# A change to a kernel

A Trainium2 kernel in Tile. Each change is traced through the code before it is run; then its result is given, and at the end why.

## The inputs

From the reference program:

~~~python
kernel_name = 'mk_gnn_ffn_d4_gnn_r32_202eb6'
~~~

The reference program's inputs, by name, type and shape:

~~~text
x: float32 [3125, 256]
src: int32 [50000]
dst: int32 [50000]
L0_gnn_W: float32 [256, 256]
L0_gnn_att_src: float32 [4, 64]
L0_gnn_att_dst: float32 [4, 64]
L0_gnn_bias: float32 [256]
L0_ffn_router_w: float32 [8, 256]
L0_ffn_w1: float32 [8, 256, 256]
L0_ffn_b1: float32 [8, 256]
L0_ffn_w2: float32 [8, 256, 256]
L0_ffn_b2: float32 [8, 256]
L1_gnn_W1: float32 [256, 256]
L1_gnn_a1_src: float32 [4, 64]
L1_gnn_a1_dst: float32 [4, 64]
L1_gnn_W2: float32 [256, 256]
L1_gnn_a2_src: float32 [1, 256]
L1_gnn_a2_dst: float32 [1, 256]
L1_ffn_U_i: float32 [256, 256]
L1_ffn_V_i: float32 [256, 256]
L1_ffn_b_i: float32 [256]
L1_ffn_U_f: float32 [256, 256]
L1_ffn_V_f: float32 [256, 256]
L1_ffn_b_f: float32 [256]
L1_ffn_U_c: float32 [256, 256]
L1_ffn_V_c: float32 [256, 256]
L1_ffn_b_c: float32 [256]
L1_ffn_U_o: float32 [256, 256]
L1_ffn_V_o: float32 [256, 256]
L1_ffn_b_o: float32 [256]
L2_gnn_W1: float32 [256, 256]
L2_gnn_b1: float32 [256]
L2_gnn_W2: float32 [256, 256]
L2_gnn_b2: float32 [256]
L2_gnn_W3: float32 [256, 256]
L2_gnn_b3: float32 [256]
L2_ffn_Wr: float32 [256, 8]
L2_ffn_br: float32 [8]
L2_ffn_ln_g: float32 [8, 256]
L2_ffn_ln_b: float32 [8, 256]
L2_ffn_W1: float32 [8, 256, 1024]
L2_ffn_b1: float32 [8, 1024]
L2_ffn_W2: float32 [8, 1024, 256]
L2_ffn_b2: float32 [8, 256]
L3_gnn_W: float32 [256, 256]
L3_ffn_Wg: float32 [256, 8]
L3_ffn_bg: float32 [8]
L3_ffn_W1: float32 [8, 256, 512]
L3_ffn_b1: float32 [8, 512]
L3_ffn_W2: float32 [8, 512, 256]
L3_ffn_b2: float32 [8, 256]
~~~

## The kernel

This version passes the check below. Parts that the changes do not touch are left out, as marked.

~~~python
from contextlib import ExitStack
import concourse.bass as bass
import concourse.tile as tile
from concourse import mybir
from concourse.ap import dram_disjoint_views
from concourse._compat import with_exitstack
from concourse.masks import make_identity
F32 = mybir.dt.float32
I32 = mybir.dt.int32
BF16 = mybir.dt.bfloat16
FP16 = mybir.dt.float16
AF = mybir.ActivationFunctionType
ALU = mybir.AluOpType
AX = mybir.AxisListType
PSUM = bass.MemoryType.PSUM
DRAM = bass.MemoryType.DRAM
P = 128
N = 3125
NT = 25
NP = NT * P
LAST = N - (NT - 1) * P
D = 256
KD = D // P
NH, HC = 4, 64
E = 8
EP, ET = 125, 400
DUMP = NP * NP
GRP = 5
# ... lines 29 to 35 stand in the diff
PE_ONLY, SP_ONLY = (mybir.EngineType.PE,), (mybir.EngineType.SP,)
GROUPS, CHUNK = 2, 49
ROUNDS = 5
SKIP = 20
TOL = 2.0**-16
# ... lines 41 to 43 left out
def spans(width):
    return [(t, min(width, NT - t)) for t in range(0, NT, width)]
def even_spans(width):
    count = -(-NT // width)
    cuts = [-(-NT * i // count) for i in range(count + 1)]
    return [(a, b - a) for a, b in zip(cuts, cuts[1:])]
class Net:
    def __init__(self, ctx, tc, w, out):
        self.tc, self.nc, self.w, self.out = tc, tc.nc, w, out
        nc = tc.nc
        const = ctx.enter_context(tc.tile_pool(name="const", bufs=1))
        dram = ctx.enter_context(tc.tile_pool(name="dram", bufs=1, space=DRAM))
        self.x = const.tile([P, NT, D], F32, name="x")
        self.ident = const.tile([P, P], F32, name="ident")
        make_identity(nc, self.ident)
        self.ones = const.tile([P, P], F32, name="ones")
# ... lines 60 to 66 stand in the diff
        nc.vector.memset(self.real, 1.0)
        nc.vector.tensor_reduce(self.real[:, NT - 1 :], self.ident[:, 0:LAST], AX.X, ALU.add)
        self.slots = dram.tile([E * EACH, D + 1], F32, name="slots")
        self.results = dram.tile([2 * NP + SLOTS * P, D], F32, name="results")
        self.after = const.tile([P, P], F32, name="after")
        nc.gpsimd.affine_select(
# ... lines 73 to 78 stand in the diff
        self.ctm = self.ct[0:DUMP, :].rearrange("(t p d) o -> p t (d o)", p=P, d=NP)
    def pool(self, ctx, name, bufs, **kw):
        if "space" not in kw:
            kw["reuse_waits"] = "tile"
        return ctx.enter_context(self.tc.tile_pool(name=name, bufs=bufs, **kw))
    def load(self, pool, name, shape, rearrange=None, **kw):
        t = pool.tile(shape, F32, name=name)
        src = self.w[name]
        self.nc.sync.dma_start(t, src.rearrange(rearrange, **kw) if rearrange else src)
        return t
    def load_matrix(self, pool, name, cols):
        return self.load(pool, name, [P, KD, cols], "(k p) o -> p k o", p=P)
# ... lines 91 to 98 left out
        for t0 in range(0, NT - 1, 6):
# ... lines 100 to 104 left out
        whole = min(n, NT - 1 - t0)
# ... lines 106 to 113 left out
        nc, few = self.nc, 5
# ... lines 115 to 140 left out
        pt = psum.tile([P, KD, P], F32, name="tp", padded_shape=[P, 512 // P, P])
# ... lines 142 to 152 left out
    def product(self, ps, xt, wt):
        for k in range(KD):
            self.nc.tensor.matmul(ps, xt[:, k, :], wt[:, k, :], start=(k == 0), stop=(k == KD - 1))
    def edges_by_window(self, ctx, c, keep):
        nc = self.nc
        psum = self.pool(ctx, "tabps", 2, space=PSUM)
        dram = self.pool(ctx, "tabdram", 1, space=DRAM)
# ... lines 160 to 164 left out
        runs = dram.tile([RUNS, 2 * P], I32, name="runs")
# ... lines 166 to 168 left out
        def number(name, pattern, rows=P, to=None, channel=0):
            shape = [rows] + [size for step, size in pattern]
            t = c.tile(shape, F32, name=name)
            nc.gpsimd.iota(
                t, pattern=pattern, base=0, channel_multiplier=channel,
                allow_small_or_imprecise_dtypes=True,
            )
            if to is None:
                return t
            short = to.tile(shape, FP16, name=name + "s")
            nc.vector.tensor_copy(short, t)
# ... lines 180 to 185 stand in the diff
        self.ones16 = keep.tile([P, 1], BF16, name="ones16")
        nc.vector.memset(self.ones16, 1.0)
        pickf = c.tile([EP, ET // PICK], F32, name="pickf")
        nc.vector.tensor_copy(pickf, picks)
        three = [EP, 2 * HALF, ET // PICK]
        below = c.tile(three, F32, name="below")
        nc.vector.tensor_tensor(
            below, pickf.unsqueeze(1).to_broadcast(three),
            starts[:EP, :].unsqueeze(2).to_broadcast(three), op=ALU.is_lt,
# ... lines 195 to 223 stand in the diff
                    nc.gpsimd.indirect_dma_start(
                        out=raw[:, i, j * P : (j + 1) * P].rearrange("p e c -> p (e c)"),
# ... lines 226 to 233 stand in the diff
        part = c.tile(sides, I32, name="part")
        low = c.tile(sides, F32, name="low")
        nc.vector.tensor_scalar(part, raw[:, :, :, 0], P - 1, None, op0=ALU.bitwise_and)
        nc.vector.tensor_copy(low, part)
        high = c.tile(sides, F32, name="high")
        nc.vector.tensor_scalar(part, raw[:, :, :, 0], 7, None, op0=ALU.logical_shift_right)
        nc.vector.tensor_copy(high, part)
        rel = c.tile(sides, F32, name="rel")
        nc.vector.tensor_copy(rel, raw[:, :, :, 1])
        for i in range(2):
            nc.vector.tensor_scalar(
                rel[:, i], rel[:, i], base[:, i : i + 1], None, op0=ALU.subtract
            )
        inside = c.tile(sides, F32, name="inside")
        nc.vector.tensor_scalar(inside, rel, 0.0, None, op0=ALU.is_ge)
        nc.vector.scalar_tensor_tensor(
            inside, rel, float(WIN), inside, op0=ALU.is_lt, op1=ALU.mult
        )
        key = c.tile(sides, F32, name="key")
        nc.vector.scalar_tensor_tensor(key, high, float(WIN), rel, op0=ALU.mult, op1=ALU.add)
        for t in (key, rel):
            nc.vector.scalar_tensor_tensor(t, t, 1.0, inside, op0=ALU.add, op1=ALU.mult)
            nc.vector.tensor_scalar(t, t, -1.0, None, op0=ALU.add)
        turned = []
        for name, of in (("relt", rel), ("lowt", low), ("keyt", key)):
            to = keep.tile([P, 2 * HALF, TILES], FP16, name=name)
            for i in range(2):
                pt = psum.tile([P, 512], F32, name="tabp")
                for j in range(TILES):
                    nc.tensor.transpose(
                        pt[:, j * HALF : (j + 1) * HALF], of[:, i, j * P : (j + 1) * P],
                        self.ident[:HALF, :HALF],
                    )
                nc.scalar.copy(
                    to[:, i * HALF : (i + 1) * HALF, :],
                    pt[:, : TILES * HALF].rearrange("p (j w) -> p w j", w=HALF),
                )
            turned.append(to)
        self.relt, self.lowt, self.keyt = turned
    def count_degrees(self, ctx, c):
# ... lines 274 to 278 left out
        nc.vector.tensor_scalar(out, odd, 0.0, float(WIN), op0=ALU.is_ge, op1=ALU.mult)
        nc.vector.tensor_add(odd, odd, out)
        pd = one.tile([P, 512], F32, name="pd")
        quarter = HALF // 10
        four = [P, quarter, 2 * WIN, 2 * TILES]
        pairs = relt.rearrange("p (q two) j -> p q (two j)", two=2)
        def some(q0):
            hot = c.tile(four, BF16, name=f"same{q0 // quarter % 2}")
            nc.vector.tensor_tensor(
                hot, pairs[:, q0 : q0 + quarter].unsqueeze(2).to_broadcast(four),
                self.rows32.unsqueeze(1).to_broadcast(four), op=ALU.is_equal,
            )
            for q in range(q0, q0 + quarter):
                t, r = divmod(q, 4)
                for j in range(2 * TILES):
                    nc.tensor.matmul(
                        pd[r * 32 : (r + 1) * 32, t : t + 1], hot[:, q - q0, :, j], self.ones16,
                        start=(j == 0), stop=(j == 2 * TILES - 1), tile_position=(0, r * 32),
# ... lines 297 to 309 stand in the diff
        for t0, n in spans(4):
            pr = psum.tile([P, 512], F32, name="tp")
            for j in range(n):
                nc.tensor.transpose(
                    pr[:, j * P : (j + 1) * P],
                    col[:, t0 + j : t0 + j + 1].to_broadcast([P, P]), self.ident,
                )
            nc.scalar.copy(to[:, t0 * P : (t0 + n) * P], pr[:, : n * P])
    def table(self, keep):
        nc = self.nc
        with ExitStack() as ctx:
            others = self.count_degrees(ctx, keep)
            acc = self.pool(ctx, "tabacc", 4, space=PSUM)
            lows = self.pool(ctx, "tablow", 2)
            hot = self.pool(ctx, "tabhot", 3)
            out = self.pool(ctx, "tabout", 2)
            keys = NT * WIN
            few, two = 8, 2
# ... lines 328 to 330 left out
                cols = out.tile([P, NT, block * WIN], F32, name="cols")
# ... lines 332 to 382 left out
            before = c.tile([P, P], F32, name="before")
# ... lines 384 to 420 left out
                    first = wk.tile([EP, block], F32, name="first")
                    nc.vector.tensor_scalar(first, prior[:, b], 0.0, None, op0=ALU.is_equal)
                    rel = wk.tile([EP, block], F32, name="rel")
# ... lines 424 to 434 left out
    def degrees(self, ctx, c, wk, di):
        nc = self.nc
        psum = self.pool(ctx, "degpsum", 1, space=PSUM)
        iota = c.tile([P, P], F32, name="iota")
# ... lines 439 to 451 left out
        pd = psum.tile([P, 512], F32, name="pd")
        eight = 8
        for t0 in range(0, ET, eight):
            hot = []
            for part, size in zip(parts, (NT, P)):
                three = [EP, eight, size]
                to = wk.tile(three, BF16, name=f"hot{size}")
                nc.vector.tensor_tensor(
                    to, iota[:EP, :size].unsqueeze(1).to_broadcast(three),
                    part[:, t0 : t0 + eight].unsqueeze(2).to_broadcast(three), op=ALU.is_equal,
                )
                hot.append(to)
            for i in range(eight):
                nc.tensor.matmul(
                    pd[:, :NT], hot[1][:, i, :], hot[0][:, i, :],
# ... lines 467 to 486 stand in the diff
        nc.sync.dma_start(wt[:, :, :D], self.w[name].rearrange("(k p) o -> p k o", p=P))
        for i, a in enumerate(att):
            row = self.load_row(pool, a, D)
            prod = pool.tile([P, KD, nh, D // nh], F32, name=a + "prod")
            nc.vector.tensor_mul(
                prod.rearrange("p k h c -> p k (h c)"), wt[:, :, :D],
                row.unsqueeze(1).to_broadcast([P, KD, D]),
            )
            nc.vector.tensor_reduce(
                wt[:, :, D + i * nh : D + (i + 1) * nh], prod, AX.X, ALU.add
            )
        return wt
    def values(self, psum, xt, wt, hv, t):
        ph = psum.tile([P, 512], F32, name="tp")
        cols = wt.shape[-1]
# ... lines 502 to 509 left out
        pt = psum.tile([P, 512], F32, name="tp")
# ... lines 511 to 515 left out
        pm = psum.tile([P, 512], F32, name="tp")
# ... lines 517 to 524 left out
        source = pool.tile(three, F32, name=name + "source")
        nc.scalar.activation(source, u, AF.Exp, scale=-0.8)
# ... lines 527 to 530 left out
        for t0, n in spans(5):
# ... lines 532 to 539 left out
        wide, two = 4, min(nh, 2)
        cpool = self.pool(ctx, name + "c", 5)
# ... lines 542 to 546 left out
                pq = psum.tile([P, 512], F32, name="tp")
# ... lines 548 to 556 left out
        for i, (t0, n) in enumerate(chunks):
# ... lines 558 to 591 left out
        pc = psum.tile([P, 512], F32, name="tp")
        nc.tensor.matmul(pc[:1, :1], count, self.ones[:, 0:1], start=True, stop=True)
        nc.vector.tensor_copy(self.flags[:, flag : flag + 1], pc[:1, :1])
    def attend4(self, ctx, name, psum, hv, prepared, loops, need, flag, done, ready=None):
# ... lines 596 to 598 left out
        two = self.pool(ctx, name + "two", 2)
        accp = self.pool(ctx, name + "acc", 2, space=PSUM)
        small, source, target = prepared
        dens = one.tile([P, NT, nh], F32, name=name + "dens")
        if loops:
            own = one.tile([P, NT, nh], F32, name=name + "own")
# ... lines 605 to 624 left out
            raw = one.tile([P, 3, 512], F32, name="raw")
# ... lines 626 to 629 left out
                pd = psum.tile([P, 4, P], F32, name="tp")
# ... lines 631 to 641 left out
                pn = psum.tile([P, 512], F32, name="tp")
# ... lines 643 to 670 left out
        two = self.pool(ctx, name + "two", 2)
        accp = self.pool(ctx, name + "acc", 6, space=PSUM)
        small, source, target = self.prepare(one, psum, name, 1, hv)
# ... lines 674 to 676 left out
            return [accp.tile([P, 512], F32, name="acc") for j in range(n)]
# ... lines 678 to 721 left out
                    xn = pw.tile([P, D], F32, name="xn")
                    self.normed(xn, x, stats, t)
                    xts[t] = pw.tile([P, KD, P], F32, name="xt")
# ... lines 725 to 735 left out
            def done(t, num, inv):
                rows = wk.tile([P, NH, HC], F32, name="rows")
                for h in range(NH):
                    nc.scalar.mul(rows[:, h, :], num[:, h, :], inv[:, h : h + 1])
                r = rows.rearrange("p h c -> p (h c)")
                nc.vector.tensor_add(r, r, bias)
                grown = wk.tile([P, D], F32, name="grown")
                nc.scalar.activation(grown, r, AF.Exp)
                nc.scalar.activation(r, r, AF.Relu)
                nc.vector.tensor_add(x[:, t, :], x[:, t, :], r)
                nc.vector.scalar_tensor_tensor(
                    x[:, t, :], grown, 1.0, x[:, t, :], op0=ALU.min, op1=ALU.add
                )
# ... lines 749 to 778 left out
                        xn = pw.tile([P, D], F32, name="xn")
                        self.normed(xn, x, stats, t)
                        xts[t] = pw.tile([P, KD, P], F32, name="xt")
# ... lines 782 to 785 left out
                    rows = wk.tile([P, NH, HC], F32, name="rows")
# ... lines 787 to 797 left out
            def done(t, num, inv):
                nc.vector.scalar_tensor_tensor(
                    x[:, t, :], num, inv, x[:, t, :], op0=ALU.mult, op1=ALU.add
                )
# ... lines 802 to 806 left out
        ph = psum.tile([P, 512], F32, name="tp")
# ... lines 808 to 811 left out
        for a, to in ((att[0], a_src), (att[1], a_dst)):
# ... lines 813 to 822 left out
        wide = 3
        cw = wide * P
        cpool = self.pool(ctx, name + "c", 6)
        one = self.pool(ctx, name + "one", 1)
        two = self.pool(ctx, name + "two", 2)
        accp = self.pool(ctx, name + "acc", 1, space=PSUM)
        psum = self.pool(ctx, name + "ps", 3, space=PSUM)
        for t0, n in spans(wide):
# ... lines 831 to 848 left out
                pt = psum.tile([P, nh, P], F32, name="tp", padded_shape=[P, NH, P])
# ... lines 850 to 864 left out
                    pt = psum.tile([P, 512], F32, name="tp")
# ... lines 866 to 894 left out
            raw = one.tile([HC + 1, NH, cw], F32, name="raw")
# ... lines 896 to 898 left out
                pt = psum.tile([P, NH, HC + 1], F32, name="tp", padded_shape=[P, NH, P])
# ... lines 900 to 907 left out
                rows = two.tile([P, NH, HC], F32, name="rows")
# ... lines 909 to 932 left out
                    xn = pw.tile([P, D], F32, name="xn")
                    self.normed(xn, x, stats, t)
                    xt = pw.tile([P, KD, P], F32, name="xt")
# ... lines 936 to 938 left out
            def done(t, rows):
                r = rows.rearrange("p h c -> p (h c)")
                nc.vector.tensor_add(r, r, bias)
                neg = wk.tile([P, D], F32, name="neg")
                nc.vector.tensor_scalar(neg, r, 0.0, None, op0=ALU.min)
                nc.scalar.activation(neg, neg, AF.Exp)
                nc.vector.tensor_scalar(r, r, 0.0, -1.0, op0=ALU.max, op1=ALU.add)
                nc.vector.tensor_add(r, r, neg)
                nc.vector.tensor_add(x[:, t, :], x[:, t, :], r)
            self.attend(ctx, "gen_g0a", NH, True, hv, scores, done)
    def gnn1_general(self):
        nc, x = self.nc, self.x
        with ExitStack() as ctx:
# ... lines 952 to 956 left out
            with ExitStack() as first:
                c1 = self.pool(first, "gen_g1const1", 1)
                hv1, scores1 = self.layer_tiles(c1, "gen_g1a", NH)
                with ExitStack() as inner:
# ... lines 961 to 966 left out
                    for t in range(NT):
                        xn = pw.tile([P, D], F32, name="xn")
                        self.normed(xn, x, stats, t)
                        xt = pw.tile([P, KD, P], F32, name="xt")
                        self.transposed(psum, xt, xn)
                        self.project(pw, psum, xt, t, wt, att, NH, hv1, scores1)
                psum2 = self.pool(first, "gen_g1ps2", 1, space=PSUM)
                def between(t, rows):
                    r = rows.rearrange("p h c -> p (h c)")
                    nc.vector.tensor_scalar(r, r, 0.0, None, op0=ALU.max)
                    xt = wk.tile([P, KD, P], F32, name="ht")
                    self.transposed(psum2, xt, r)
                    self.project(wk, psum2, xt, t, wt2, att2, 1, hv2, scores2)
                self.attend(first, "gen_g1a", NH, False, hv1, scores1, between)
            def done(t, rows):
                nc.vector.tensor_add(
# ... lines 983 to 1039 stand in the diff
            disc = c.tile([P, NT], F32, name="disc")
            if loops:
                nc.gpsimd.tensor_tensor(disc, self.deg, self.expo, op=ALU.pow)
                dis = other.tile([P, NP], F32, name="dis")
            else:
                experts.open_weights(0)
                experts.open_weights(1)
                some = c.tile([P, NT], F32, name="some")
                nc.vector.tensor_scalar(some, self.deg, -1.0, 0.0, op0=ALU.add, op1=ALU.is_gt)
                nc.vector.tensor_scalar(disc, self.deg, -1.0, 1.0, op0=ALU.add, op1=ALU.max)
                nc.gpsimd.tensor_tensor(disc, disc, self.expo, op=ALU.pow)
# ... lines 1051 to 1057 stand in the diff
                xts[t] = wk.tile([P, KD, P], F32, name="xt")
                if bias is not None:
                    nc.vector.tensor_add(x[:, t, :], x[:, t, :], bias)
                return self.transposed(psum, xts[t], xn)
            def use(t):
# ... lines 1063 to 1074 stand in the diff
                        a = agg[:, f, :w]
# ... lines 1076 to 1086 stand in the diff
                experts.open_weights(0)
            def add(t, acc):
                nc.vector.scalar_tensor_tensor(
                    x[:, t, :], acc, disc[:, t : t + 1], x[:, t, :], op0=ALU.mult, op1=ALU.add
                )
# ... lines 1092 to 1098 stand in the diff
        J = D // Q
        W = NG * J
        G, L = GROUPS, CHUNK
        T = G * R * L
        with ExitStack() as ctx:
            c = self.pool(ctx, name + "const", 1)
            us = self.load(c, "lstm_u", [P, KD, Q, W], "(k p) q g j -> p k q (g j)", p=P)
            vs = self.load(c, "lstm_v", [P, KD, Q, W], "p k q g j -> p k q (g j)")
            bs = c.tile([P, W], F32, name="bs")
            for q in range(Q):
                row = self.w["lstm_b"][:, q].rearrange("o g j -> o (g j)")
# ... lines 1110 to 1139 left out
                    xn = wk.tile([P, D], F32, name="xn")
# ... lines 1141 to 1163 left out
                    first = wk.tile([P, 2, J], F32, name="first")
# ... lines 1165 to 1241 left out
            with ExitStack() as inner:
                hall = self.pool(inner, name + "all", 1).tile([P, KD, NP], F32, name="hall")
                nc.gpsimd.memset(hall[:, :, T:], 0.0)
                for k in range(KD):
                    nc.vector.tensor_scalar(
                        hall[:, k, :T].rearrange("p (b g s) -> p g s b", g=G, s=L),
                        hist[:, :, :, k, :], 0.5, None, op0=ALU.mult,
                    )
                psum = self.pool(inner, name + "outps", 4, space=PSUM)
                for t in range(NT):
                    po = psum.tile([P, 512], F32, name="po")
                    for k in range(KD):
                        nc.tensor.transpose(
                            po[:, k * P : (k + 1) * P], hall[:, k, t * P : (t + 1) * P], self.ident
                        )
                    xs = x[:, t, :].rearrange("p (q k r) -> p k q r", k=KD, r=R)
# ... lines 1258 to 1263 stand in the diff
                 few=2):
        self.net, self.nc, self.tc, self.name, self.hid = net, net.nc, net.tc, name, hid
        self.names = (w1, w2)
        self.own, self.keep, self.weighted, self.store = gain is not None, keep_tokens, weighted, store
        nc = self.nc
        self.ctx, self.few, self.mats = ctx, few, [None, None]
        c = self.c = net.pool(ctx, name + "const", 1)
        self.router = net.load_matrix(c, router, E)
        self.bias = net.load_row(c, bias, E) if bias else None
# ... lines 1273 to 1280 left out
        self.first = c.tile([P, E], F32, name="first")
        self.upto = c.tile([P, E], F32, name="upto")
# ... lines 1283 to 1296 left out
        self.share = c.tile([P, NT, 2], F32, name="share")
# ... lines 1298 to 1305 left out
        for i, (each, base) in enumerate(((FOUR, 0), (P // FOUR, 0), (P // FOUR, P))):
            number = c.tile([P, E], F32, name=f"number{i}")
            nc.gpsimd.iota(
                number, pattern=[[-each, E]], base=base, channel_multiplier=1,
                allow_small_or_imprecise_dtypes=True,
            )
            mine = self.whose[:, i, :]
            nc.vector.tensor_scalar(mine, number, 0.0, None, op0=ALU.is_ge)
            nc.vector.scalar_tensor_tensor(
                mine, number, float(each), mine, op0=ALU.is_lt, op1=ALU.mult
            )
            nc.vector.tensor_mul(number, number, mine)
            nc.vector.tensor_reduce(self.behind[:, i : i + 1], number, AX.X, ALU.add)
        self.earlier = c.tile([P, E, E], F32, name="earlier")
        nc.vector.memset(self.earlier, 0.0)
        for e in range(1, E):
            nc.vector.memset(self.earlier[:, e, 0:e], 1.0)
    def begin(self, ctx):
# ... lines 1324 to 1329 stand in the diff
            pool = self.net.pool(self.ctx, self.name + f"w{which}", 1)
            t = self.mats[which] = pool.tile([P, E * size], F32, name="w")
        for e in range(E):
            nc.sync.dma_start(
                t[:, e * size : (e + 1) * size].rearrange("p (k o) -> p k o", k=size // self.cols(which)),
                self.net.w[self.names[which]][e].rearrange("(k p) o -> p k o", p=P),
            )
    def cols(self, which):
        return D if which else self.hid
    def normalized(self, src, dsts):
        nc, n = self.nc, len(src)
# ... lines 1341 to 1352 left out
    def front(self, psum, t0, n):
        nc, net, wk, x = self.nc, self.net, self.wk, self.net.x
        few = self.few
        ts = slice(t0, t0 + n)
        src = [x[:, t, :] for t in range(t0, t0 + n)]
        got = {}
        def norm():
            rows = got["rows"] = self.big.tile([P, few, 2, D + 1], F32, name="rows")
# ... lines 1361 to 1376 left out
            pl = psum.tile([P, 512], F32, name="tp")
# ... lines 1378 to 1399 left out
            pr = psum.tile([P, 512], F32, name="tp")
# ... lines 1401 to 1420 left out
            nc.vector.tensor_copy(got["rows"][:, :n, :, D], self.rows_to[:, ts, :])
        def clear():
# ... lines 1423 to 1439 left out
                zeros = self.big.tile([P, few, 2, D + 1], F32, name="rows")
# ... lines 1441 to 1444 left out
            for i, (m, size) in enumerate(((FOUR * E, 1), (P, FOUR), (P, FOUR))):
                nc.gpsimd.indirect_dma_start(
                    out=view.rearrange("(b r) d -> b (r d)", r=size),
                    out_offset=bass.IndirectOffsetOnAxis(ap=to[:m, i : i + 1], axis=0),
                    in_=zeros[:m, : size * (D + 1)], in_offset=None,
                )
        def send(j):
            t = t0 + j
            m = P if t < NT - 1 else LAST
            for r in range(2):
                nc.gpsimd.indirect_dma_start(
                    out=net.slot_views[(2 * t + r) % len(net.slot_views)],
                    out_offset=bass.IndirectOffsetOnAxis(ap=self.sloti[:m, t, r : r + 1], axis=0),
# ... lines 1458 to 1464 stand in the diff
        nc = self.nc
        count = pool.tile([P, E], F32, name="count")
        nc.vector.tensor_sub(count, self.upto, self.first)
        whole = pool.tile([P, E], I32, name="whole")
        nc.vector.tensor_scalar(whole, count, float(P - 1), None, op0=ALU.add)
        nc.vector.tensor_scalar(whole, whole, 7, None, op0=ALU.logical_shift_right)
        tiles = pool.tile([P, E], F32, name="tiles")
        nc.vector.tensor_copy(tiles, whole)
# ... lines 1473 to 1477 left out
        number = pool.tile([P, SLOTS], F32, name="number")
        nc.gpsimd.iota(
            number, pattern=[[1, SLOTS]], base=0, channel_multiplier=0,
            allow_small_or_imprecise_dtypes=True,
        )
        experts = pool.tile([P, E], F32, name="experts")
        nc.gpsimd.iota(
            experts, pattern=[[1, E]], base=0, channel_multiplier=0,
# ... lines 1486 to 1502 left out
        left = pool.tile([P, SLOTS], F32, name="left")
# ... lines 1504 to 1508 left out
        nc.vector.tensor_scalar(self.valid, left, self.place, None, op0=ALU.is_gt)
# ... lines 1510 to 1522 left out
        nc.vector.tensor_scalar(start, start, float(P), None, op0=ALU.mult)
# ... lines 1524 to 1544 left out
        share = self.share
# ... lines 1546 to 1556 left out
        nc, net, tc, x = self.nc, self.net, self.tc, self.net.x
        hid = self.hid
        nhc = hid // P
        wide = min(hid, 512)
# ... lines 1561 to 1594 left out
                xt = st["xt"] = wk.tile([P, KD, P], F32, name="xt")
                pt = psum.tile([P, 512], F32, name="tp")
# ... lines 1597 to 1609 left out
                to = st["to"] = wk.tile([P, 1], I32, name="to")
# ... lines 1611 to 1635 left out
                    pt = pst.tile([P, 512], F32, name="pt")
# ... lines 1637 to 1646 left out
                py = psy.tile([P, 512], F32, name="py")
# ... lines 1648 to 1660 left out
                pt = psum.tile([P, 512], F32, name="tp")
# ... lines 1662 to 1664 left out
                pb = psum.tile([P, 512], F32, name="tp")
# ... lines 1666 to 1676 left out
                got = rp.tile([P, 3, 2, D], F32, name="got")
# ... lines 1678 to 1702 left out
def first_experts(net, ctx, name):
    return Experts(
        net, ctx, name, 256, "L0_ffn_router_w", "L0_ffn_w1", "L0_ffn_b1", "L0_ffn_w2",
        "L0_ffn_b2", keep_tokens=True, few=4,
    )
def last_blocks(net, name):
    with ExitStack() as part:
        f2 = Experts(
            net, part, "f2" + name, 1024, "L2_ffn_Wr", "L2_ffn_W1", "L2_ffn_b1", "L2_ffn_W2",
            "L2_ffn_b2", bias="L2_ffn_br", gain="L2_ffn_ln_g", shift="L2_ffn_ln_b",
# ... lines 1713 to 1719 stand in the diff
        f3 = Experts(
# ... lines 1721 to 1727 stand in the diff
    net.zero_table()
    net.build_table()
    with ExitStack() as part:
        f0 = first_experts(net, part, "f0general")
        net.gnn0_general()
        with ExitStack() as ctx:
            psum = net.pool(ctx, "gen_f0ps", 2, space=PSUM)
            f0.begin(ctx)
            for t0, n in spans(4):
# ... lines 1737 to 1745 left out
    net = Net(ctx, tc, w, out)
# ... lines 1747 to 1788 left out
    for part, to in (("U", "lstm_u"), ("V", "lstm_v"), ("b", "lstm_b")):
# ... lines 1790 to 1813 left out
~~~

## The check

Each version is built for the chip and then run in the instruction-level simulator with its race detector on. The run must end, and the outputs must be finite and agree with the reference within bounds. A version can fail by a data race, a semaphore race, a deadlock, NaN or inf, wrong values, a read of memory that it has not written, or a refusal by the build. The simulator fills memory that was never written with NaN and refuses most reads of bytes that still belong to an earlier tile. Tile gives a tile its slot at its first write; tiles of one tag take their slots in the order in which the code first writes them, while other ready work may be reordered; a deadlock over slots is found when the kernel is built.

## Change 1, to the kernel above

~~~diff
--- before.py
+++ after.py
@@ -29,7 +29,12 @@
 WIN, HALF = 16, 100
 CAP, RUN, PICK = 384, 32, 25
 TILES = CAP // P
-RUNS = -(-(EP * ET // RUN + 1 + (TILES - 1) * (P // RUN)) // 16) * 16
+GROUP, MANY = 32, 5
+QUAD = P // GROUP
+APART = 16
+GROUPED = (NT - APART) * QUAD
+BEHIND = 22
+RUNS = -(-(EP * ET // RUN + 1 + (MANY - 1) * (P // RUN)) // 16) * 16
 EACH = NP + P
 FOUR = 4
 SLOTS = (2 * N + E * (P - 1)) // P
@@ -60,7 +65,7 @@
         nc.vector.memset(self.ones, 1.0)
         self.expo = const.tile([P, NT], F32, name="expo")
         nc.vector.memset(self.expo, -0.5)
-        self.flags = const.tile([1, 5], F32, name="flags")
+        self.flags = const.tile([1, 6], F32, name="flags")
         nc.vector.memset(self.flags, 0.0)
         self.deg = const.tile([P, NT], F32, name="deg")
         self.real = const.tile([P, NT], F32, name="real")
@@ -73,6 +78,14 @@
             out=self.after, in_=self.ones, compare_op=ALU.is_gt, fill=0.0, base=0,
             pattern=[[1, P]], channel_multiplier=-1,
         )
+        self.from_ = const.tile([P, GROUPED, MANY], I32, name="from")
+        self.within = const.tile([P, GROUPED, MANY], F32, name="within")
+        self.places = const.tile([P, GROUP], F32, name="places")
+        nc.gpsimd.iota(
+            self.places, pattern=[[1, GROUP]], base=0, channel_multiplier=0,
+            allow_small_or_imprecise_dtypes=True,
+        )
+        self.rows = [dram.tile([NP, D], F32, name=f"rows{i}") for i in range(4)]
         self.ct = dram.tile([DUMP + P, 1], F32, name="ct")
         self.slot_views = dram_disjoint_views(self.slots, 8)
         self.result_views = dram_disjoint_views(self.results, 4)
@@ -180,6 +193,8 @@
             return short
         starts = number("starts", [[WIN, 2 * HALF]])
         base = number("base", [[WIN * HALF, 2]], HALF, channel=WIN)
+        base32 = number("basegroup", [[0, 1]], GROUPED, channel=GROUP)
+        nc.vector.tensor_scalar(base32, base32, float(APART * P), None, op0=ALU.add)
         self.keys3 = number("keys3", [[1, NT * WIN], [0, TILES]], to=keep)
         self.keys6 = number("keys6", [[1, P], [0, 2 * TILES]], to=keep)
         self.rows32 = number("rows32", [[1, 2 * WIN], [0, 2 * TILES]], to=keep)
@@ -195,29 +210,38 @@
         )
         some = c.tile([EP, 2 * HALF], F32, name="some")
         nc.vector.tensor_reduce(some, below, AX.X, ALU.add)
-        row = c.tile([HALF, 2], I32, name="row")
-        first = c.tile([HALF, 2], F32, name="first")
+        row = c.tile([HALF, 3], I32, name="row")
+        first = c.tile([HALF, 3], F32, name="first")
+        nc.vector.memset(first, 0.0)
         ps = psum.tile([P, 512], F32, name="tabp")
         for i in range(2):
             nc.tensor.matmul(
                 ps[:HALF, i : i + 1], some[:, i * HALF : (i + 1) * HALF], self.ones[:EP, 0:1],
                 start=True, stop=True,
             )
-        nc.vector.tensor_scalar(
-            first, ps[:HALF, :2], float(PICK), float(-PICK), op0=ALU.mult, op1=ALU.add
-        )
+        two = GROUP // WIN
+        nc.tensor.matmul(
+            ps[:GROUPED, 2:3], some[:, APART * P // WIN :: two], self.ones[:EP, 0:1],
+            start=True, stop=True,
+        )
+        for m, cut in ((HALF, slice(0, 2)), (GROUPED, slice(2, 3))):
+            nc.vector.tensor_scalar(
+                first[:m, cut], ps[:m, cut], float(PICK), float(-PICK),
+                op0=ALU.mult, op1=ALU.add,
+            )
         nc.vector.tensor_scalar(first, first, 0.0, None, op0=ALU.max)
         nc.vector.tensor_copy(row, first)
         nc.vector.tensor_scalar(row, row, RUN.bit_length() - 1, None, op0=ALU.logical_shift_right)
-        rows = c.tile([HALF, 2, TILES], I32, name="rows")
-        for j in range(TILES):
+        rows = c.tile([HALF, 3, MANY], I32, name="rows")
+        for j in range(MANY):
             nc.vector.tensor_scalar(
                 rows[:, :, j], row, float(j * P // RUN), None, op0=ALU.add
             )
-        return runs, rows, base, psum
-    def edges_by_column(self, c, keep, after, runs, rows, base, psum):
+        return runs, rows, (base, base32), psum
+    def edges_by_column(self, c, keep, after, runs, rows, bases, psum):
         nc = self.nc
         raw = c.tile([HALF, 2, CAP, 2], I32, name="raw")
+        raw32 = c.tile([GROUPED, MANY * P, 2], I32, name="rawgroup")
         with self.tc.issue_after(self.last_pow):
             for i in range(2):
                 for j in range(TILES):
@@ -226,8 +250,45 @@
                         out_offset=None, in_=runs,
                         in_offset=bass.IndirectOffsetOnAxis(ap=rows[:, i, j : j + 1], axis=0),
                     )
+            for j in range(MANY):
+                nc.gpsimd.indirect_dma_start(
+                    out=raw32[:, j * P : (j + 1) * P].rearrange("p e c -> p (e c)"),
+                    out_offset=None, in_=runs,
+                    in_offset=bass.IndirectOffsetOnAxis(
+                        ap=rows[:GROUPED, 2, j : j + 1], axis=0
+                    ),
+                )
         with self.tc.issue_after(after):
-            self.numbers_by_column(c, keep, raw, base, psum)
+            self.numbers_by_column(c, keep, raw, bases[0], psum)
+            self.numbers_by_group(c, keep, raw32, bases[1], psum)
+    def numbers_by_group(self, c, keep, raw, base, psum):
+        nc = self.nc
+        sides = [GROUPED, MANY * P]
+        source = c.tile(sides, F32, name="source")
+        nc.vector.tensor_copy(source, raw[:, :, 0])
+        nc.vector.tensor_scalar(source, source, 0.0, None, op0=ALU.max)
+        rel = c.tile(sides, F32, name="relgroup")
+        nc.vector.tensor_copy(rel, raw[:, :, 1])
+        nc.vector.tensor_scalar(rel, rel, base, None, op0=ALU.subtract)
+        inside = c.tile(sides, F32, name="insidegroup")
+        nc.vector.tensor_scalar(inside, rel, 0.0, None, op0=ALU.is_ge)
+        nc.vector.scalar_tensor_tensor(
+            inside, rel, float(GROUP), inside, op0=ALU.is_lt, op1=ALU.mult
+        )
+        self.found = keep.tile([GROUPED, 1], F32, name="found")
+        nc.vector.tensor_reduce(self.found, inside, AX.X, ALU.add)
+        nc.vector.scalar_tensor_tensor(rel, rel, 1.0, inside, op0=ALU.add, op1=ALU.mult)
+        nc.vector.tensor_scalar(rel, rel, -1.0, None, op0=ALU.add)
+        for of, to in ((source, self.from_), (rel, self.within)):
+            pt = psum.tile([P, 512], F32, name="tabp")
+            for j in range(MANY):
+                nc.tensor.transpose(
+                    pt[:, j * GROUPED : (j + 1) * GROUPED], of[:, j * P : (j + 1) * P],
+                    self.ident[:GROUPED, :GROUPED],
+                )
+            nc.vector.tensor_copy(
+                to, pt[:, : MANY * GROUPED].rearrange("p (j w) -> p w j", w=GROUPED)
+            )
     def numbers_by_column(self, c, keep, raw, base, psum):
         nc = self.nc
         sides = [HALF, 2, CAP]
@@ -297,13 +358,25 @@
                     )
         def sums():
             nc.vector.tensor_scalar(self.deg, pd[:, :NT], 1.0, None, op0=ALU.add)
-            matched = c.tile([P, 1], F32, name="matched")
-            nc.vector.tensor_reduce(matched, pd[:, :NT], AX.X, ALU.add)
+            matched = c.tile([P, 2], F32, name="matched")
+            nc.vector.tensor_reduce(matched[:, 0:1], pd[:, :NT], AX.X, ALU.add)
+            nc.vector.tensor_reduce(matched[:, 1:2], pd[:, APART:NT], AX.X, ALU.add)
             pm = one.tile([P, 512], F32, name="pm")
-            nc.tensor.matmul(pm[:1, :1], matched, self.ones[:, 0:1], start=True, stop=True)
+            for i in range(2):
+                nc.tensor.matmul(
+                    pm[:1, i : i + 1], matched[:, i : i + 1], self.ones[:, 0:1],
+                    start=True, stop=True,
+                )
+            nc.tensor.matmul(
+                pm[:1, 2:3], self.found, self.ones[:GROUPED, 0:1], start=True, stop=True
+            )
             nc.vector.tensor_scalar(
                 self.flags[:, 0:1], pm[:1, :1], -1.0, float(EP * ET), op0=ALU.mult, op1=ALU.add
             )
+            left = self.flags[:, 5:6]
+            nc.vector.tensor_copy(left, pm[:1, 2:3])
+            nc.vector.tensor_sub(left, pm[:1, 1:2], left)
+            nc.vector.tensor_scalar(left, left, 0.0, None, op0=ALU.max)
         return [lambda q0=q0: some(q0) for q0 in range(0, HALF, quarter)] + [sums]
     def on_all_partitions(self, to, col, psum):
         nc = self.nc
@@ -467,20 +540,25 @@
                     start=(t0 + i == 0), stop=(t0 + i == ET - 1),
                 )
         nc.vector.tensor_scalar(self.deg, pd[:, :NT], 1.0, None, op0=ALU.add)
-    def table_columns(self, pool, t0, n, width, loops):
+    def table_columns(self, pool, t0, n, width, loops, few=GRP):
         nc = self.nc
         groups = []
-        for g in range(NT // GRP):
-            c = pool.tile([P, GRP, width], F32, name="c")
+        for s in range(0, NT, few):
+            m = min(few, NT - s)
+            c = pool.tile([P, few * width], F32, name="c").rearrange("p (s d) -> p s d", s=few)
             nc.sync.dma_start(
-                c[:, :, : n * P], self.ctm[:, g * GRP : (g + 1) * GRP, t0 * P : (t0 + n) * P]
+                c[:, :m, : n * P], self.ctm[:, s : s + m, t0 * P : (t0 + n) * P]
             )
             for t in range(t0, t0 + n):
-                if loops and t // GRP == g:
-                    own = c[:, t % GRP, (t - t0) * P : (t - t0 + 1) * P]
+                if loops and s <= t < s + m:
+                    own = c[:, t - s, (t - t0) * P : (t - t0 + 1) * P]
                     nc.vector.tensor_add(own, own, self.ident)
             groups.append(c)
-        return [groups[s // GRP][:, s % GRP, : n * P] for s in range(NT)]
+        return [groups[s // few][:, s % few, : n * P] for s in range(NT)]
+    def put_rows(self, to, src, t0, n):
+        self.nc.scalar.dma_start(
+            to[t0 * P : (t0 + n) * P, :].rearrange("(t p) d -> p t d", p=P), src[:, t0 : t0 + n, :]
+        )
     def attention_weights(self, pool, name, att, nh):
         nc = self.nc
         wt = pool.tile([P, KD, D + 2 * nh], F32, name=name + "x")
@@ -983,57 +1061,74 @@
                     x[:, t, :], x[:, t, :], rows.rearrange("p h c -> p (h c)")
                 )
             self.attend(ctx, "gen_g1b", 1, False, hv2, scores2, done)
-    def convolve(self, cpool, accp, loops, hs, done):
-        nc = self.nc
+    def convolve(self, cpool, accp, loops, hs, done, apart=None):
         wide = 4
-        for t0, n in spans(wide):
+        dense = apart.start if apart else NT
+        step = 0
+        for t0 in range(0, dense, wide):
+            n = min(wide, dense - t0)
             cols = self.table_columns(cpool, t0, n, wide * P, False)
             acc = [accp.tile([P, wide * P], F32, name=f"acc{f}") for f in range(KD)]
             for s in range(NT):
                 for f in range(KD):
                     lhs = hs[:, s, f * P : (f + 1) * P]
-                    nc.tensor.matmul(
+                    self.nc.tensor.matmul(
                         acc[f][:, : n * P], lhs, cols[s], start=(s == 0), stop=(s == NT - 1)
                     )
                     if loops and t0 <= s < t0 + n:
                         cut = slice((s - t0) * P, (s - t0 + 1) * P)
-                        nc.tensor.matmul(
+                        self.nc.tensor.matmul(
                             acc[f][:, cut], lhs, self.ident, start=False, stop=(s == NT - 1),
                             skip_group_check=True,
                         )
+                step += 1
+                if apart:
+                    apart.upto(step / (dense / wide * NT))
             done(t0, n, acc)
-    def convolve_rows(self, cpool, accp, loops, hs, done, ready):
-        nc = self.nc
-        wide = 4
-        for t0, n in spans(wide):
-            cols = self.table_columns(cpool, t0, n, wide * P, False)
-            for t in range(t0, t0 + n):
-                cut = slice((t - t0) * P, (t - t0 + 1) * P)
-                acc = accp.tile([P, wide * P], F32, name=f"acc{t % KD}")
-                for s in range(NT):
+        if apart:
+            apart.upto(2)
+    def convolve_rows(self, cpool, accp, loops, hs, done, ready, apart=None):
+        nc = self.nc
+        wide = 2
+        dense = apart.start if apart else NT
+        step = 0
+        for t0 in range(0, dense, wide):
+            n = min(wide, dense - t0)
+            cols = self.table_columns(cpool, t0, n, wide * P, False, few=4 * GRP // wide)
+            acc = [accp.tile([P, 4 * P], F32, name=f"acc{t}") for t in range(n)]
+            for s in range(NT):
+                for t in range(n):
                     nc.tensor.matmul(
-                        acc[:, :D], cols[s][:, cut], hs[:, s, :],
+                        acc[t][:, :D], cols[s][:, t * P : (t + 1) * P], hs[:, s, :],
                         start=(s == 0), stop=(s == NT - 1 and not loops),
                     )
+                step += 1
+                if apart:
+                    apart.upto(step / (-(-dense // wide) * NT))
+            for t in range(n):
                 if loops:
-                    nc.tensor.matmul(acc[:, :D], self.ident, hs[:, t, :], start=False, stop=True)
-                done(t, acc[:, :D])
-                if t % 2 == 1 or t == NT - 1:
-                    ready(t - t % 2, t % 2 + 1)
-    def gcn(self, name, weights, biases, loops, experts):
+                    nc.tensor.matmul(
+                        acc[t][:, :D], self.ident, hs[:, t0 + t, :], start=False, stop=True
+                    )
+                done(t0 + t, acc[t][:, :D])
+            ready(t0, n)
+        if apart:
+            apart.upto(2)
+    def gcn(self, name, weights, biases, loops, experts, gather=True):
         nc, x = self.nc, self.x
         with ExitStack() as ctx:
             c = self.pool(ctx, name + "const", 1)
             last = self.pool(ctx, name + "hs", 1)
-            wk = self.pool(ctx, name + "work", 4)
-            cpool = self.pool(ctx, name + "c", 5)
+            cpool = self.pool(ctx, name + "c", 3)
             accp = self.pool(ctx, name + "acc", 2, space=PSUM)
-            psum = self.pool(ctx, name + "ps", 4, space=PSUM)
+            psum = self.pool(ctx, name + "ps", 3, space=PSUM)
+            places = Gathered.pools(self, ctx, name) if gather else None
             experts.begin(ctx)
             inner = ctx.enter_context(ExitStack())
+            wk = self.pool(inner, name + "work", 4)
             if len(weights) > 1:
                 other = self.pool(inner, name + "hs2", 1)
-                aggs = self.pool(inner, name + "agg", 3)
+                aggs = self.pool(inner, name + "agg", 2)
             wts = [self.load_matrix(c, w, D) for w in weights]
             bs = [self.load(c, b, [P, KD]) for b in biases[:-1]]
             bias = self.load_row(c, biases[-1], D) if biases else None
@@ -1051,7 +1146,11 @@
                 nc.vector.tensor_mul(disc, disc, some)
             stats = self.norm_stats(c, x)
             hs = last.tile([P, NT, D], F32, name="hs")
+            rows = list(self.rows) if loops else self.rows[3:]
             xts = {}
+            def put(src, t0, n):
+                if gather:
+                    self.put_rows(rows[0], src, t0, n)
             def turn(t):
                 xn = wk.tile([P, D], F32, name="xn")
                 self.normed(xn, x, stats, t)
@@ -1063,12 +1162,19 @@
                 ph = psum.tile([P, 512], F32, name="tp")
                 self.product(ph[:, :D], xts[t], wts[0])
                 nc.scalar.mul(hs[:, t, :], ph[:, :D], disc[:, t : t + 1])
+                if t % 5 == 4:
+                    put(hs, t - 4, 5)
             self.in_line(turn, use)
             if loops:
                 self.on_all_partitions(dis, disc, psum)
             for i in range(len(weights) - 1):
                 after = (other, last)[i].tile([P, NT, D], F32, name="hs")
-                def done(t0, n, acc, i=i, after=after):
+                source = rows.pop(0)
+                def next_layer(t, xt, i=i, after=after):
+                    po = psum.tile([P, 512], F32, name="tp")
+                    self.product(po[:, :D], xt, wts[i + 1])
+                    nc.scalar.mul(after[:, t, :], po[:, :D], disc[:, t : t + 1])
+                def done(t0, n, acc, i=i, after=after, next_layer=next_layer):
                     w = n * P
                     agg = aggs.tile([P, KD, 4 * P], F32, name="agg")
                     for f in range(KD):
@@ -1076,11 +1182,26 @@
                         nc.vector.tensor_mul(a, acc[f][:, :w], dis[:, t0 * P : t0 * P + w])
                         nc.scalar.activation(a, a, AF.Relu, bias=bs[i][:, f : f + 1])
                     for j in range(n):
-                        t = t0 + j
-                        po = psum.tile([P, 512], F32, name="tp")
-                        self.product(po[:, :D], agg[:, :, j * P : (j + 1) * P], wts[i + 1])
-                        nc.scalar.mul(after[:, t, :], po[:, :D], disc[:, t : t + 1])
-                self.convolve(cpool, accp, loops, hs, done)
+                        next_layer(t0 + j, agg[:, :, j * P : (j + 1) * P])
+                    put(after, t0, n)
+                def done_apart(t, acc, i=i, after=after, next_layer=next_layer):
+                    agg = wk.tile([P, D], F32, name="xn")
+                    nc.scalar.mul(agg, acc, disc[:, t : t + 1])
+                    pt = psum.tile([P, 512], F32, name="tp")
+                    xt = wk.tile([P, KD, P], F32, name="xt")
+                    for k in range(KD):
+                        cut = slice(k * P, (k + 1) * P)
+                        nc.tensor.transpose(pt[:, cut], agg[:, cut], self.ident)
+                        nc.scalar.activation(
+                            xt[:, k, :], pt[:, cut], AF.Relu, bias=bs[i][:, k : k + 1]
+                        )
+                    next_layer(t, xt)
+                    put(after, t, 1)
+                apart = (
+                    Gathered(self, places, source, hs, loops, APART, 25.4, 245.0, done_apart)
+                    if gather else None
+                )
+                self.convolve(cpool, accp, loops, hs, done, apart)
                 hs = after
             inner.close()
             if loops:
@@ -1092,7 +1213,15 @@
             def ready(t0, n):
                 for piece in experts.front(psum, t0, n):
                     piece()
-            self.convolve_rows(cpool, accp, loops, hs, add, ready)
+            def add_apart(t, acc):
+                add(t, acc)
+                if t % 2 == 1 or t == NT - 1:
+                    ready(t - t % 2, t % 2 + 1)
+            apart = (
+                Gathered(self, places, rows[0], hs, loops, APART + 2, 33.0, 270.0, add_apart)
+                if gather else None
+            )
+            self.convolve_rows(cpool, accp, loops, hs, add, ready, apart)
     def recurrence(self, name, general=False):
         nc, x = self.nc, self.x
         Q, R, NG = 4, 32, 3
@@ -1258,6 +1387,62 @@
                     nc.vector.tensor_add(
                         xs, xs, po[:, :D].rearrange("p (k q r) -> p k q r", k=KD, r=R)
                     )
+class Gathered:
+    def __init__(self, net, places, rows, hs, loops, start, each, whole, done):
+        self.net, self.rows, self.hs, self.loops, self.done = net, rows, hs, loops, done
+        self.pool, self.hots, self.psum = places
+        self.start, self.each, self.whole = start, each, whole
+        self.todo = [
+            (t, g, j) for t in range(start, NT) for j in range(MANY) for g in range(QUAD)
+        ]
+        self.got, self.next = [], start
+        self.fetch(BEHIND)
+    @staticmethod
+    def pools(net, ctx, name):
+        return (
+            net.pool(ctx, name + "edge", BEHIND), net.pool(ctx, name + "hot", 1),
+            net.pool(ctx, name + "edgeacc", 1, space=PSUM),
+        )
+    def fetch(self, upto):
+        for t, g, j in self.todo[len(self.got) : upto]:
+            tile = self.pool.tile([P, D], F32, name="edge")
+            index = self.net.from_[:, (t - APART) * QUAD + g, j : j + 1]
+            self.net.nc.gpsimd.indirect_dma_start(
+                out=tile, out_offset=None, in_=self.rows,
+                in_offset=bass.IndirectOffsetOnAxis(ap=index, axis=0),
+            )
+            self.got.append(tile)
+    def upto(self, share):
+        while self.next < NT and (self.next + 1 - self.start) * self.each <= share * self.whole - 5:
+            self.tile(self.next)
+            self.next += 1
+    def tile(self, t):
+        net, nc = self.net, self.net.nc
+        four = [P, QUAD * MANY, GROUP]
+        hot = self.hots.tile(four, F32, name="hot")
+        w = (t - APART) * QUAD
+        within = net.within[:, w : w + QUAD, :].rearrange("p g j -> p (g j)")
+        nc.vector.tensor_tensor(
+            hot, within.unsqueeze(2).to_broadcast(four),
+            net.places.unsqueeze(1).to_broadcast(four), op=ALU.is_equal,
+        )
+        acc = self.psum.tile([P, 512], F32, name="edgeacc")
+        if self.loops:
+            nc.tensor.matmul(
+                acc[:, :D], net.ident, self.hs[:, t, :], start=True, stop=False,
+                skip_group_check=True,
+            )
+        base = (t - self.start) * QUAD * MANY
+        for j in range(MANY):
+            for g in range(QUAD):
+                n = base + j * QUAD + g
+                nc.tensor.matmul(
+                    acc[g * GROUP : (g + 1) * GROUP, :D], hot[:, g * MANY + j, :], self.got[n],
+                    start=(j == 0 and not self.loops), stop=(j == MANY - 1),
+                    tile_position=(0, g * GROUP), skip_group_check=True,
+                )
+                self.fetch(n + 1 + BEHIND)
+        self.done(t, acc[:, :D])
 class Experts:
     def __init__(self, net, ctx, name, hid, router, w1, b1, w2, b2, bias=None, gain=None,
                  shift=None, keep_tokens=False, weighted=True, store=False,
@@ -1324,6 +1509,7 @@
         self.wk = self.net.pool(ctx, self.name + "front", 2)
         self.big = self.net.pool(ctx, self.name + "frontrows", 4 // self.few)
         self.nc.vector.tensor_copy(self.upto, self.first)
+        self.sent = 0
     def open_weights(self, which):
         nc, size = self.nc, 2 * self.hid
         with self.tc.using_default_side("right"):
@@ -1458,7 +1644,8 @@
                     in_=got["rows"][:m, j, r, :], in_offset=None,
                 )
         pieces = [norm] + [lambda j=j: turn(j) for j in range(n)] + [route, place]
-        if t0 + n == NT:
+        self.sent += n
+        if self.sent == NT:
             pieces.append(clear)
         return pieces + [lambda j=j: send(j) for j in range(n)]
     def schedule(self, pool):
@@ -1713,7 +1900,7 @@
         )
         net.gcn(
             "g2" + name, [f"L2_gnn_W{i}" for i in (1, 2, 3)], [f"L2_gnn_b{i}" for i in (1, 2, 3)],
-            True, f2,
+            True, f2, gather=not name,
         )
         f2.run()
     with ExitStack() as part:
@@ -1721,7 +1908,7 @@
             net, part, "f3" + name, 512, "L3_ffn_Wg", "L3_ffn_W1", "L3_ffn_b1", "L3_ffn_W2",
             "L3_ffn_b2", bias="L3_ffn_bg", weighted=False, store=True,
         )
-        net.gcn("g3" + name, ["L3_gnn_W"], [], False, f3)
+        net.gcn("g3" + name, ["L3_gnn_W"], [], False, f3, gather=not name)
         f3.run()
 def general(net):
     net.load_x()
~~~

### Trace

1. Hunks in order.
- Constants: `GROUP, MANY = 32, 5`, QUAD 4, APART 16, GROUPED (25-16)*4 = 36, BEHIND 22; RUNS is re-formed.
- Net: flags becomes [1,6]; new const tiles from_, within, places; four DRAM tiles rows0..3.
- edges_by_window: base32, a third column in row/first/rows, one more matmul in ps.
- edges_by_column: raw32, five more gathers, `numbers_by_group`.
- sums: matched [P,2], pm columns 0..2, flags column 5.
- table_columns: flat tile "c", parameter few; new put_rows.
- convolve, convolve_rows, gcn: sparse tail, pool counts, wk moved to inner.
- Gathered: tags edge, hot, edgeacc.
- Experts: `self.sent` decides clear. last_blocks: `gather=not name`.

2. RUNS: 50000//32 = 1562, +1 +16 = 1579, rounded to 1584. The old one, 1571, also rounds to 1584. The DRAM tile keeps its size. Largest row is about 1561 + 4*4 = 1577, below 1584, so the gather is in bounds. The filling of runs stands in left-out lines and keeps its size.

3. Window starts. `some[:, APART * P // WIN :: two]` is 128::2 of 200, giving 36 columns at nodes 2048, 2080, ..., 3168. base32 = 32p + 2048 matches. The output is `ps[:GROUPED, 2:3]` with start and stop. Its start clears bits, not data, per the Trainium skill's page on PSUM; columns 0 and 1 are single matmuls, so they survive. `nc.vector.memset(first, 0.0)` covers rows 36..99 of column 2 before `max` reads all three columns. Nothing unwritten is read.

4. Is 640 edges enough for 32 nodes? The mean is 512, start slack up to about 57. The margin is near three deviations per group. An overrun raises column 5: matched edges of columns 16..24 minus found. Which code reads column 5 is left out. On ordinary inputs it is zero.

5. numbers_by_group. source is clamped with `max` 0, so negative padding gathers row 0. Columns outside get within = -1, which equals no place 0..31. Transposes: [36,128] to [128,36], five at 36-column offsets, 180 columns of 512. The copy rearranges `p (j w) -> p w j` into [P,36,5]. found is [36,1], used as lhsT with `self.ones[:GROUPED, 0:1]`, giving [1,1]. It is written by the same call that writes relt, which count_degrees needs too. `tensor_sub(left, pm[:1, 1:2], left)` has one PSUM input, which the PSUM rules allow.

6. Does Gathered keep its order? todo runs t, then j, then g. In tile, n = base + j*4 + g, base = (t-start)*20. First: t=16, n=0..19, matching got[0..19]. Middle: t=20, base 80. Last: t=24, base 160, n to 179; todo has 180. The second use starts at 18: `index` uses (t-APART)*QUAD+g, so t=18 gives 8, right, while base uses start, also right.

7. Slots of edge: 22. The constructor writes tiles 0..21. After matmul n, `self.fetch(n + 1 + BEHIND)` reaches index n+22, which needs slot n, whose only reader was matmul n. The chain always goes forward; no cycle. hot (1) and edgeacc (1) wait only for the previous tile's matmuls and done.

8. Banks: accp 2 x (acc0, acc1) = 4, psum 3, edgeacc 1: eight. All are one bank wide. Inside edgeacc, four column tiles write quadrants g*32. With loops, the identity matmul starts the whole bank and later ones use start False, since `start=(j == 0 and not self.loops)`. Without loops each j==0 start clears only its quadrant's bits, as the PSUM page says of zero regions. All use row tile 0, so the row-tile collision does not arise. Stationary [128,32], moving [128,256]: legal.

9. cpool drops 5 to 3, yet convolve's table_columns still writes five tiles "c" up front. Does it hang? Group 3 needs group 0's slot; group 0's readers are matmuls s=0..4, which need only groups 0 and acc. The later loads of tag `c` wait behind it, but no matmul of s<5 needs any of them. Group 4 waits on s=5..9 likewise. It drains. convolve_rows: few = 10, groups 0-9, 10-19, 20-24: three tiles. Sizes are 5*512 = 10*256 = 2560 words.

10. Which DRAM rows are read? With loops the list is rows0..3. use puts hs to rows0 at t = 4, 9, ..., 24, five tiles each, all 25. Layer 0 pops rows0 as source; put(after) then goes to rows1. The dense done puts 4 tiles at t0 = 0,4,8,12; done_apart puts 16..24. Layer 1 reads rows1, writes rows2; the last layer reads rows2. Without loops rows[3:] serves g3. Every gather reads a complete tensor, and these are tile accesses that Tile orders.

11. Does done_apart compute the same? Dense acc is feature-major, multiplied by dis along columns. Here acc is node-major, so `nc.scalar.mul(agg, acc, disc[:, t : t + 1])`, transpose, then Relu with bias bs[:, k]: the same value. Row g*32+r is node t*128+g*32+r, as needed.

12. hs slots: last has one slot; layer 1's after reuses the first hs. Its readers (layer 0 matmuls, identity in Gathered, put) all precede and need nothing of layer 1. Convolve's end calls `apart.upto(2)`: 2*245-5 covers 9*25.4 = 228.6, so all nine are finished. For the last layer 7*33 = 231 against 535, complete too.

13. front now runs out of order. t=24 comes at share 236/270 = 0.874, step 197 of 225, inside t0=14; ready(14,2) and ready(16,2) follow. add_apart sends 18-19, 20-21, 22-23, 24. The sum reaches 25 at ready(16,2), and `if self.sent == NT` appends clear there, after route and place. begin resets sent. send keeps `m = P if t < NT - 1 else LAST` by t. Whether left-out lines of front depend on tile order cannot be seen; slot order among tokens alone does not alter results.

14. convolve_rows: the identity uses `hs[:, t0 + t, :]`, matching the node tile; stop is left to that matmul. The general path has t0=24, n=1: only acc0, fine.

15. Space. cpool -20480 B, agg -4096 B, edge +22528, hot +2560, new consts about 1.6 KB: growth of about 2 KB in g2, 6 KB in g3's projection stage, where wk still lives. The total cannot be formed from the printed lines. g3's visible large parts (x, hs, c, edge, weights 64 KiB, rows, wk) come near 185 KiB of roughly 208. wk closes before g2 opens its 64 KiB weights.

16. Weighing: no certain fault appears. The riskiest new access is the indirect gather of rows by from_; `nc.vector.tensor_scalar(source, source, 0.0, None, op0=ALU.max)` and the full puts close it. What remains are left-out lines: order inside front, and space. The forecast is a pass.

Verdict before the run: it passes the check (chance of passing: 74 in 100).

### Result

The version passed the check.

## Why change 1 passed

A near version produced NaN or inf:

~~~text
NonfiniteError: slots_76 has 15934 nan elements, 48.4375%
~~~

From that version to this one:

~~~diff
--- before.py
+++ after.py
@@ -1510,4 +1510,5 @@
         self.big = self.net.pool(ctx, self.name + "frontrows", 4 // self.few)
         self.nc.vector.tensor_copy(self.upto, self.first)
+        self.sent = 0
     def open_weights(self, which):
         nc, size = self.nc, 2 * self.hid
@@ -1644,5 +1645,6 @@
                 )
         pieces = [norm] + [lambda j=j: turn(j) for j in range(n)] + [route, place]
-        if t0 + n == NT:
+        self.sent += n
+        if self.sent == NT:
             pieces.append(clear)
         return pieces + [lambda j=j: send(j) for j in range(n)]
~~~

The easiest place to break was the zero fill behind each expert's last token. `convolve_rows` no longer finishes tiles in ascending order. By the printed schedule, `ready(24, 1)` comes inside the dense block t0 = 14, when, with its own tile, 14 + 7 = 21 tiles have been counted. `ready(14, 2)` and `ready(16, 2)` follow.

The near version kept `if t0 + n == NT:`, so it appended `clear` at that early call. The four later tiles then placed 4 × 128 × 2 = 1024 more rows. The zeros likely went behind ends that were not yet final; the lines that form their indices are left out. Rows behind the true ends kept the NaN that the simulator puts in unwritten memory.

The message fits: 15934 / 0.484375 = 32896 = 128 × 257, one slot tile of width D + 1, and 15934 = 62 × 257, so 62 whole rows. It does not say which layer or expert.

Here `self.sent += n` and `if self.sent == NT:` tie `clear` to the 25th tile in any order, and `begin` resets the count. `clear` stands after `place` in the pieces, so the last tokens are counted. The rule comes from the code. In the old kernel the ascending calls made `t0 + n == NT` the last one.

On a chip. No chip run of this version is shown, and a pass in the simulator leaves that open.

The trace in hindsight. Step 13 decided it: it followed the calls to `ready`, put t = 24 at step 197 of 225, and found that the count reaches 25 only at `ready(16,2)`. That recounts exactly, and the near run confirms the hazard. The step did not say what an early `clear` would leave behind; the message shows 62 unwritten rows. Step 13 also left open, for left-out lines of `front`, whether tile order matters; the pass settles this for the tested inputs. The space guess of step 15, whose total could not be formed from the printed lines ("near 185 KiB" sums only the visible large parts), is settled only in that the build accepted it. Step 4's "On ordinary inputs it is zero" was likewise a guess: the pass shows agreement, and does not print the flag.

To carry over. When a change makes tiles finish out of index order, check every action tied to the last index; one that needs the final counts of all tiles, such as a fill behind the final counts, must come after the last tile done, for instance by tying it to the number of tiles done.
